# A change to a kernel

A Trainium2 kernel in raw Bass. Each change is traced through the code before it is run; then its result is given, and at the end why.

## The inputs

From the reference program:

~~~python
kernel_name = 'mk_metaformer_d1_conv_nhwc512_r2_6e2c9d'
~~~

The reference program's inputs, by name, type and shape:

~~~text
x: float32 [8, 48, 48, 256]
L0_conv_W_in: float32 [256, 1024]
L0_conv_conv_k: float32 [3, 3, 1, 512]
L0_conv_W_xproj: float32 [512, 40]
L0_conv_W_dt: float32 [8, 512]
L0_conv_b_dt: float32 [512]
L0_conv_A_log: float32 [16]
L0_conv_Dskip: float32 [512]
L0_conv_W_dtN: float32 [512, 16]
L0_conv_b_dtN: float32 [16]
L0_conv_ln_g: float32 [512]
L0_conv_ln_b: float32 [512]
L0_conv_W_out: float32 [512, 256]
L0_conv_b_out: float32 [256]
~~~

## The kernel

This version passes the check below. Parts that the changes do not touch are left out, as marked.

~~~python
from contextlib import ExitStack
import concourse.bass as bass
from concourse import mybir
F32 = mybir.dt.float32
I32 = mybir.dt.int32
ALU = mybir.AluOpType
ACT = mybir.ActivationFunctionType
AX_X = mybir.AxisListType.X
P = 128
IMAGES, SIDE, DM = 8, 48, 256
DI, NS, DTR = 512, 16, 8
NC = DI // P
KM = DM // P
ROWS = 8
TOK = ROWS * SIDE
KT = TOK // P
TPB = SIDE // ROWS
TILES = IMAGES * TPB
BLOCKS = DI // 32
POOL_Q = 3
QS = 4
NG = 4
STEPS = NG * QS
RING = 4
XH_TILES = 3
XLN_TILES = 3
SEM_DMA = 16
B_ROW, C_ROW = 32, 64
XP_ROWS = 96
class Tile:
    def __init__(self, b, s):
        self.b, self.s = b, s
        self.idx = b * TPB + s
        self.half = b * (TPB // 2) + s // 2
    def at(self, n):
        return Tile(self.b, self.s + n)
    def exists(self):
        return not isinstance(self.b, int) or 0 <= self.idx < TILES
    def after(self, n):
        return not isinstance(self.b, int) or self.idx >= n
    def first_of_image(self):
        return self.s % TPB == 0
    def last_of_image(self):
        return self.s % TPB == TPB - 1
# ... lines 45 to 63 left out
def build(nc, x, W_in, conv_k, W_xproj, W_dt, b_dt, A_log, Dskip, W_dtN, b_dtN, ln_g, ln_b, W_out, b_out, out):
    x_tiles = x.rearrange("b (s r) w m -> (b s) (r w) m", r=ROWS).rearrange("i (k p) m -> i p k m", p=P)
    out_tiles = out.rearrange("b (s r) w m -> (b s) (r w) m", r=ROWS).rearrange("i (k p) m -> i p k m", p=P)
    with ExitStack() as ctx:
        def sb(name, shape, dt=F32):
            return ctx.enter_context(nc.sbuf_tensor(name, shape, dt))
        def pb(name):
            return ctx.enter_context(nc.psum_tensor(name, [P, 512], F32))
        def sem(name):
            return ctx.enter_context(nc.semaphore(name))
        win = sb("win", [P, KM, 2 * DI])
        wout = sb("wout", [P, NC, DM])
        wxp = sb("wxp", [P, NG, XP_ROWS])
        wdt = sb("wdt", [DTR + 1, DI])
        wdtn = sb("wdtn", [P, NG, B_ROW + NS])
        taps = sb("taps", [P, 3, BLOCKS])
        conv_w = sb("conv_w", [P, 3, BLOCKS, 32])
        ident = sb("ident", [P, P])
        mean_w = sb("mean_w", [P, P])
        nsum = sb("nsum", [P, 32])
# ... lines 84 to 89 left out
        a4 = sb("a4", [P, QS])
        bout = sb("bout", [1, DM])
        ones_row = sb("ones_row", [1, P])
        one_c = sb("one_c", [P, 1])
# ... lines 94 to 97 left out
        score16 = sb("score16", [P, 16])
        xin = sb("xin", [P, KT, DM])
        st1 = sb("st1", [P, KT, 6])
        wait_pad1 = sb("wait_pad1", [P, 1])
# ... lines 102 to 122 left out
        sz = sb("sz", [P, NG, TOK])
        res = sb("res", [P, KT, DM])
        st2 = sb("st2", [P, KT, 6])
        mv2 = sb("mv2", [P, KT, 2])
        rs2 = sb("rs2", [P, KT])
# ... lines 128 to 146 left out
        ps_dt = ps_d + ps_c
        ps_out = [ps_w[1], ps_w[0], ps_d[1]]
        bounce = nc.dram_tensor("bounce", [2, 2, NS, TOK], F32, kind="Internal").ap()
        weights_in = sem("weights_in")
# ... lines 151 to 204 left out
        gated = sem("gated")
        out_done = sem("out_done")
        res_loaded = sem("res_loaded")
        res_added = sem("res_added")
        ln2_stat = sem("ln2_stat")
        ln2_var = sem("ln2_var")
        ln2_log = sem("ln2_log")
        ln2_rstd = sem("ln2_rstd")
# ... lines 213 to 216 left out
        WEIGHT_DMAS = 3 + 4 * 3 + NG + 1 + NC + 2 + 2 * 4 + 3
        block = ctx.enter_context(nc.Block())
        @block.sync
        def _(sp):
            def load(dst, src):
                sp.dma_start(dst, src, allow_slow_non_contiguous=True).then_inc(weights_in, SEM_DMA)
            def load_weights():
                for y in range(3):
# ... lines 225 to 251 left out
            def load_stack(t, g):
                buf = g % 2
                newest = t.at(1) if t.at(1).exists() else t
                if g == 0:
                    sp.wait_ge(xh_ready, newest.idx * NC + NC)
                if g > 1:
                    sp.wait_ge(conv_done, t.idx * NG + g - 1)
                for quad, dst_row, src_row, rows in stack_parts(t):
                    dst = xh4[32 * quad:32 * quad + 32, buf, :, dst_row:dst_row + rows, :]
                    src = zero_row[:] if src_row is None else xh[32 * g:32 * g + 32, :, src_row:src_row + rows, :]
                    sp.dma_start(dst, src).then_inc(xh4_loaded[buf], SEM_DMA)
            def load_x(t):
                if t.after(1):
                    sp.wait_ge(xt_done, t.idx * KM)
                sp.dma_start(xin[:], x_tiles[t.idx]).then_inc(xin_loaded, SEM_DMA)
# ... lines 267 to 284 left out
            def load_states(t):
# ... lines 286 to 288 left out
                if t.after(2):
                    sp.wait_ge(u_ready, t.at(-1).idx * STEPS)
                    sp.wait_ge(pool_u_ready, t.at(-1).idx * STEPS)
                    sp.wait_ge(g_ready, t.at(-1).idx * STEPS)
                    full = t.half * (4 * SEM_DMA)
                    sp.wait_ge(db4_loaded[par], full)
# ... lines 295 to 304 left out
            def load_residual(t):
                if t.after(1):
                    sp.wait_ge(out_stored, t.idx * SEM_DMA)
                sp.dma_start(res[:], x_tiles[t.idx]).then_inc(res_loaded, SEM_DMA)
            def store(t):
                sp.wait_ge(final_ready, t.idx + 1)
                sp.dma_start(out_tiles[t.idx], res[:]).then_inc(out_stored, SEM_DMA)
            def body(b):
                for s in range(TPB):
                    i = Tile(b, s)
                    load_group(i, 1)
                    if i.at(3).exists():
                        load_x(i.at(3))
                    if i.at(1).exists():
                        for g in range(NG):
                            load_stack(i.at(1), g)
                    load_group(i, 2)
                    load_group(i, 3)
                    if i.at(-2).exists():
                        store(i.at(-2))
                    if i.at(-1).exists():
                        load_residual(i.at(-1))
                    if i.at(1).exists():
                        load_group(i.at(1), 0)
                        load_states(i.at(1))
            load_x(Tile(0, 0))
            sp.dma_start(win[:], W_in.rearrange("(k p) n -> p k n", p=P)).then_inc(win_in, SEM_DMA)
# ... lines 332 to 349 left out
        def _(pe):
            def transpose_x(t, ps_free):
                pe.wait_ge(xln_ready, t.idx + 1)
                for m in range(KM):
                    ps_free(m)
                    for k in range(KT):
                        mm = pe.transpose(ps_c[m][:, k * P:(k + 1) * P], xin[:, k, m * P:(m + 1) * P], ident[:])
                    mm.then_inc(xt_done, 1)
            def project(t, c):
                if c == 0:
                    pe.wait_ge(xlnT_ready, t.idx * KM + KM)
                if c >= 2:
                    pe.wait_ge(xh_ready, t.idx * NC + c - 1)
                for m in range(KM):
                    mm = pe.matmul(ps_c[c % 2][:, 0:TOK], win[:, m, c * P:(c + 1) * P], xlnT[:, t.s % XLN_TILES, m, :],
                                   start=m == 0, stop=m == KM - 1)
                mm.then_inc(proj_done, 1)
            def conv(t, g, newest):
                if g < 2:
                    pe.wait_ge(xh_ready, newest.idx * NC + g + 3)
                else:
                    pe.wait_ge(xc_ready, t.idx * NG + g - 1)
                pe.wait_ge(xh4_loaded[g % 2], t.idx * (8 * SEM_DMA) + (g // 2 + 1) * 4 * SEM_DMA)
                for dx in range(3):
                    for c in range(NC):
                        mm = pe.matmul(ps_c[g % 2][32 * c:32 * c + 32, 0:TOK], conv_w[:, dx, NG * c + g, :],
                                       xh4[:, g % 2, c, :, dx:dx + SIDE], start=dx == 0, stop=dx == 2,
                                       skip_group_check=True)
                mm.then_inc(conv_done, 1)
            def x_project(t):
                pe.wait_ge(xc_ready, t.idx * NG + NG)
                if t.after(2):
                    pe.wait_ge(centred, t.idx - 1)
                for g in range(NG):
                    mm = pe.matmul(ps_w[0][0:XP_ROWS, 0:TOK], wxp[:, g, :], xc[:, t.s % 2, g, :],
                                   start=g == 0, stop=g == NG - 1)
                mm.then_inc(xproj_done, 1)
            def dt_project(t):
                pe.wait_ge(xp_ready, t.idx + 1)
                if t.after(1):
                    pe.wait_ge(db_ready, t.idx)
                if t.after(3):
                    pe.wait_ge(res_added, t.idx * KT - 2 * KT)
                for g in range(NG):
                    pe.matmul(ps_dt[g][:, 0:TOK], wdt[:, g * P:(g + 1) * P], xp[0:DTR + 1, :],
                              start=True, stop=True).then_inc(dtp_done, 1)
            def dtn_project(t):
                pe.wait_ge(dt_ready, t.idx * NG + NG)
                for g in range(NG):
                    mm = pe.matmul(ps_d[0][0:B_ROW + NS, 0:TOK], wdtn[:, g, :], dt[:, g, :],
                                   start=g == 0, stop=g == NG - 1)
                mm.then_inc(dtn_done, 1)
            def sum_states(i, st):
                g, q = st // QS, st % QS
                bank = ps_y[g % 2]
                if q == 0:
                    if i.after(1) or g > 1:
                        pe.wait_ge(y_ready, i.idx * NG + g - 1)
                    pe.wait_ge(x4_loaded[g % 2], i.idx * (8 * SEM_DMA) + (g // 2 + 1) * 4 * SEM_DMA)
                    for c in range(NC):
                        mm = pe.matmul(bank[32 * c:32 * c + 32, 0:TOK], skip_w[:, g, c, :], x4[:, g % 2, c, :],
                                       start=True, stop=False, skip_group_check=True)
                    mm.then_inc(skip_added, QS)
                pe.wait_ge(g_ready, i.idx * STEPS + st + 1)
                for c in range(NC):
                    mm = pe.matmul(bank[32 * c:32 * c + 32, 0:TOK], nsum[:], uhg[:, st % RING, c, :],
                                   start=False, stop=q == QS - 1, skip_group_check=True)
                mm.then_inc(g_used, 1)
            def y_mean(t):
                pe.wait_ge(y_ready, t.idx * NG + NG)
                pe.wait_ge(sz_ready, t.idx * NG + NG)
                if t.after(1):
                    pe.wait_ge(res_added, t.idx * KT - KT + 2)
                for g in range(NG):
                    mm = pe.matmul(ps_w[0][:, 0:TOK], mean_w[:], y[:, t.s % 2, g, :], start=g == 0, stop=g == NG - 1)
                mm.then_inc(mean_done, 1)
            def y_var(t, lo, hi):
                if lo == 0:
                    pe.wait_ge(sz_ready, t.idx * NG + 3)
                    if t.after(1):
                        pe.wait_ge(res_added, t.idx * KT - KT + 1)
                for g in range(lo, hi):
                    pe.wait_ge(squared, t.idx * NG + g + 1)
                    pe.matmul(ps_w[1][:, 0:TOK], mean_w[:], sq[:, g, :],
                              start=g == 0, stop=g == NG - 1).then_inc(sq_used, 1)
            def z_project(t, g):
                bank = ps_w[1 - g % 2]
                if g == 0:
                    pe.wait_ge(xlnT_ready, t.idx * KM + KM)
                    if t.after(1):
                        pe.wait_ge(rstd_ready, t.idx)
                elif g == 1:
                    if t.at(1).exists():
                        pe.wait_ge(xp_ready, t.idx + 2)
                    if t.after(1):
# ... lines 445 to 447 left out
                for m in range(KM):
                    mm = pe.matmul(bank[:, 0:TOK], win[:, m, DI + g * P:DI + (g + 1) * P],
                                   xlnT[:, t.s % XLN_TILES, m, :], start=m == 0, stop=m == KM - 1)
                mm.then_inc(z_done, 1)
            def out_project(t, k):
                nxt = t.at(1)
                if k == 0:
                    pe.wait_ge(gated, t.idx * NG + NG)
                    pe.wait_ge(rstd_ready, t.idx + 1)
                    if nxt.exists():
                        pe.wait_ge(sz_ready, nxt.idx * NG + 3)
                elif k == 1:
                    pe.wait_ge(centred, t.idx + 1)
                    if nxt.exists():
                        pe.wait_ge(sz_ready, nxt.idx * NG + 4)
                else:
                    if t.after(1):
                        pe.wait_ge(res_added, t.idx * KT)
                    if nxt.at(1).exists():
                        pe.wait_ge(dt_ready, nxt.idx * NG + NG + 2)
                for g in range(NG):
                    pe.matmul(ps_out[k][:, 0:DM], y[:, t.s % 2, g, k * P:(k + 1) * P], wout[:, g, :],
                              start=g == 0, stop=False)
                pe.matmul(ps_out[k][:, 0:DM], ones_row[:], bout[:], start=False, stop=True).then_inc(out_done, 1)
            def body(b):
                for s in range(TPB):
                    i = Tile(b, s)
                    prev, nxt, ahead = i.at(-1), i.at(1), i.at(3)
                    for st in range(STEPS):
                        if nxt.exists():
                            if st == 7:
                                x_project(nxt)
                            if st == 8:
                                dt_project(nxt)
                        if st == 10:
                            z_project(i, 0)
                            z_project(i, 1)
                        if prev.exists() and st == 14:
                            out_project(prev, 0)
                            out_project(prev, 1)
                        if ahead.exists() and st == 15:
                            project(ahead, 2)
                            project(ahead, 3)
                        if st >= 2:
                            sum_states(i, st - 2)
                        elif prev.exists():
                            sum_states(prev, st + STEPS - 2)
                        if nxt.exists():
                            if 1 <= st <= NG:
                                conv(nxt, st - 1, nxt.at(1) if nxt.at(1).exists() else nxt)
                            if st == 12:
                                dtn_project(nxt)
                        if ahead.exists() and st == 12:
                            transpose_x(ahead, lambda m: pe.wait_ge(dt_ready, nxt.idx * NG + 3 + m))
                        if st == 11:
                            z_project(i, 2)
                            z_project(i, 3)
                        if prev.exists():
                            if st == 2:
                                y_mean(prev)
                            if st == 5:
                                y_var(prev, 0, NG)
                            if st == 14:
                                out_project(prev, 2)
                        if ahead.exists() and st == 13:
                            project(ahead, 0)
                            project(ahead, 1)
            def start_tile(t, ps_free):
                transpose_x(t, ps_free)
                for c in range(NC):
                    project(t, c)
# ... lines 519 to 535 left out
            body(IMAGES - 1)
            last = Tile(IMAGES - 1, TPB - 1)
            sum_states(last, STEPS - 2)
            sum_states(last, STEPS - 1)
            y_mean(last)
            y_var(last, 0, NG)
            for k in range(KT):
                out_project(last, k)
        @block.scalar
        def _(act):
            def decay(i, st):
                g, q = st // QS, st % QS
                if q == 0:
                    act.wait_ge(dt4_loaded[g % 2], i.idx * (8 * SEM_DMA) + (g // 2 + 1) * 4 * SEM_DMA)
                if i.after(1) or st > 1:
                    act.wait_ge(h_ready, i.idx * STEPS + st - 1)
                act.activation(a[:, st % 2], dt4[:, g % 2], ACT.Exp, scale=a4[:, q:q + 1]).then_inc(a_ready, 1)
            def ln1_log_var(t):
                act.wait_ge(ln1_var, t.idx + 1)
                if t.after(1):
                    act.wait_ge(xln_ready, t.idx)
                act.activation(rs1[:], mv1[:, :, 1], ACT.Ln, bias=eps1[:]).then_inc(ln1_log, 1)
            def ln1_scale(t):
                act.wait_ge(ln1_log, t.idx + 1)
                act.activation(rs1[:], rs1[:], ACT.Exp, scale=-0.5).then_inc(ln1_rstd, 1)
            def ln2_scale(t):
                act.wait_ge(ln2_var, t.idx + 1)
                if t.after(1):
                    act.wait_ge(final_ready, t.idx)
                act.activation(rs2[:], mv2[:, :, 1], ACT.Ln, bias=eps2[:]).then_inc(ln2_log, 1)
                act.wait_ge(ln2_log, t.idx + 1)
                act.activation(rs2[:], rs2[:], ACT.Exp, scale=-0.5).then_inc(ln2_rstd, 1)
            def copy_xlnT(t):
                for m in range(KM):
                    act.wait_ge(xt_done, t.idx * KM + m + 1)
                    if t.after(3) and m == 0:
                        act.wait_ge(z_done, t.idx * NG - 2 * NG)
                    act.activation(xlnT[:, t.s % XLN_TILES, m, :], ps_c[m][:, 0:TOK], ACT.Copy).then_inc(xlnT_ready, 1)
            def copy_xh(t, c):
                act.wait_ge(proj_done, t.idx * NC + c + 1)
                if t.after(3) and c == 0:
                    for n in range(2):
                        act.wait_ge(xh4_loaded[n], t.idx * (8 * SEM_DMA) - 8 * SEM_DMA)
                slot = t.s % XH_TILES
                act.activation(xh[:, c, slot * ROWS:(slot + 1) * ROWS, 1:1 + SIDE],
                               ps_c[c % 2][:, 0:TOK].rearrange("p (r w) -> p r w", r=ROWS), ACT.Copy) \
                   .then_inc(xh_ready, 1)
            def copy_xc(t, g):
                act.wait_ge(conv_done, t.idx * NG + g + 1)
                if t.after(2) and g == 0:
                    for n in range(2):
                        act.wait_ge(x4_loaded[n], t.idx * (8 * SEM_DMA) - 8 * SEM_DMA)
                act.activation(xc[:, t.s % 2, g, :], ps_c[g % 2][:, 0:TOK], ACT.Copy).then_inc(xc_ready, 1)
            def copy_xp(t):
                act.wait_ge(xproj_done, t.idx + 1)
                if t.after(1):
                    act.wait_ge(dtp_done, t.idx * NC)
                    act.wait_ge(db_ready, t.idx)
                    act.wait_ge(bounced, t.idx * (2 * SEM_DMA))
                act.activation(xp[:], ps_w[0][0:XP_ROWS, 0:TOK], ACT.Identity, bias=xp_one[:]).then_inc(xp_ready, 1)
            def softplus_abs(t, g):
                act.wait_ge(dtp_done, t.idx * NG + g + 1)
                if t.after(1) and g == 0:
                    for n in range(2):
                        act.wait_ge(dt4_loaded[n], t.idx * (8 * SEM_DMA))
                    act.wait_ge(dtn_done, t.idx)
                act.activation(dt[:, g, :], ps_dt[g][:, 0:TOK], ACT.Abs).then_inc(sp_abs, 1)
            def softplus_exp(t, g):
                act.wait_ge(sp_abs, t.idx * NG + g + 1)
                act.activation(dt[:, g, :], dt[:, g, :], ACT.Exp, scale=-1.0).then_inc(sp_exp, 1)
            def softplus_log(t, g):
                act.wait_ge(sp_exp, t.idx * NG + g + 1)
                act.activation(dt[:, g, :], dt[:, g, :], ACT.Ln, bias=one_c[:]).then_inc(sp_log, 1)
            def copy_y(i, g):
                act.wait_ge(g_used, i.idx * STEPS + QS * (g + 1))
                if i.after(2) and g == 0:
                    act.wait_ge(out_done, i.idx * KT - KT)
                act.activation(y[:, i.s % 2, g, :], ps_y[g % 2][:, 0:TOK], ACT.Copy).then_inc(y_ready, 1)
            def square(t, g):
                if g == 0:
                    act.wait_ge(centred, t.idx + 1)
                    if t.after(1):
                        act.wait_ge(sq_used, t.idx * NG)
                act.activation(sq[:, g, :], y[:, t.s % 2, g, :], ACT.Square).then_inc(squared, 1)
            def y_log_var(t):
                act.wait_ge(sq_used, t.idx * NG + NG)
                if t.after(1):
                    act.wait_ge(normed, t.idx * NG)
                act.activation(rstd[:], ps_w[1][:, 0:TOK], ACT.Ln, bias=eps2[:]).then_inc(var_log, 1)
            def y_scale(t):
                act.wait_ge(var_log, t.idx + 1)
                act.activation(rstd[:], rstd[:], ACT.Exp, scale=-0.5).then_inc(rstd_ready, 1)
            def gate(t, g):
                if t.after(1) and g == 0:
                    act.wait_ge(gated, t.idx * NG)
                act.wait_ge(z_done, t.idx * NG + g + 1)
                act.activation(sz[:, g, :], ps_w[1 - g % 2][:, 0:TOK], ACT.Silu).then_inc(sz_ready, 1)
            def body(b):
                for s in range(TPB):
                    i = Tile(b, s)
                    prev, nxt, ahead = i.at(-1), i.at(1), i.at(3)
                    for st in range(STEPS):
                        decay(i, st)
                        if st == 0 and i.after(1) and i.at(2).exists():
                            copy_xh(i.at(2), 2)
                            copy_xh(i.at(2), 3)
                        if nxt.exists():
                            if 3 <= st < 3 + NG:
                                copy_xc(nxt, st - 3)
                            if st == 8:
                                copy_xp(nxt)
                        if prev.exists():
                            if st == 1 and i.after(2):
                                ln2_scale(i.at(-2))
                            if st == 2:
                                copy_y(prev, 3)
                            if st == 5:
                                for g in range(NG):
                                    square(prev, g)
                            if st == 7:
                                y_log_var(prev)
                                y_scale(prev)
                        if st in (6, 10, 14):
                            copy_y(i, (st - 6) // 4)
                        if st == 9 and nxt.exists():
                            for g in range(NG):
                                softplus_abs(nxt, g)
                            for g in range(NG):
                                softplus_exp(nxt, g)
                        if st == 10:
                            if nxt.exists():
                                for g in range(NG):
                                    softplus_log(nxt, g)
                            if ahead.exists():
                                ln1_log_var(ahead)
                                ln1_scale(ahead)
                        if st == 11:
                            gate(i, 0)
                            gate(i, 1)
                        if st == 12:
                            gate(i, 2)
                            gate(i, 3)
                        if ahead.exists():
                            if st == 13:
                                copy_xlnT(ahead)
                            if st == 15:
                                copy_xh(ahead, 0)
                                copy_xh(ahead, 1)
            def ln1(t):
                ln1_log_var(t)
                ln1_scale(t)
            def copy_tile(t):
                copy_xlnT(t)
                for c in range(NC):
                    copy_xh(t, c)
# ... lines 691 to 697 left out
            act.activation(a4[:], a4[:], ACT.Exp).then_inc(a_exp, 1)
            t = Tile(0, 0)
            for g in range(NG):
                copy_xc(t, g)
            act.wait_ge(nsum_set, 7)
            copy_xp(t)
            for g in range(NG):
                softplus_abs(t, g)
            for g in range(NG):
                softplus_exp(t, g)
            for g in range(NG):
                softplus_log(t, g)
            ln1(Tile(0, 2))
            copy_tile(Tile(0, 2))
            act.wait_ge(masks_set, 2)
            body(0)
            with act.Fori(1, IMAGES - 1) as b:
                body(b)
            body(IMAGES - 1)
            last = Tile(IMAGES - 1, TPB - 1)
            ln2_scale(last.at(-1))
            copy_y(last, 3)
            for g in range(NG):
                square(last, g)
            y_log_var(last)
            y_scale(last)
            ln2_scale(last)
        FFN = 14
        @block.vector
        def _(dve):
            def step_input(i, st):
                g, q = st // QS, st % QS
                if q == 0:
                    dve.wait_ge(x4_loaded[g % 2], i.idx * (8 * SEM_DMA) + (g // 2 + 1) * 4 * SEM_DMA)
                if st == 0:
                    dve.wait_ge(db4_loaded[i.s % 2], i.half * (4 * SEM_DMA) + 4 * SEM_DMA)
                if i.after(1) or st >= RING:
                    dve.wait_ge(g_used, i.idx * STEPS + st - RING + 1)
                dve.tensor_tensor(uhg[:, st % RING], x4[:, g % 2],
                                  db4[:, i.s % 2, q:q + 1, :].broadcast_to([P, NC, TOK]), ALU.mult) \
                   .then_inc(u_ready, 2 if q == POOL_Q - 1 else 1)
            def recur(i, st):
                g, q = st // QS, st % QS
                if q == POOL_Q:
                    dve.wait_ge(pool_u_ready, i.idx * STEPS + QS * (g + 1))
                else:
                    dve.wait_ge(u_ready, i.idx * STEPS + st + (2 if q == POOL_Q - 1 else 1))
                dve.wait_ge(a_ready, i.idx * STEPS + st + 1)
                if not i.first_of_image():
                    dve.wait_ge(carry_saved, i.idx * STEPS - STEPS + st + 1)
                for c in range(NC):
                    h0 = 0.0 if i.first_of_image() else carry[:, st, c:c + 1]
                    ins = dve.tensor_tensor_scan(uhg[:, st % RING, c, :], a[:, st % 2, c, :], uhg[:, st % RING, c, :],
                                                 h0, ALU.mult, ALU.add)
                ins.then_inc(h_ready, 1)
            def ln1_stats(t):
                dve.wait_ge(xin_loaded, t.idx * SEM_DMA + SEM_DMA)
                for k in range(KT):
                    ins = dve.bn_stats(st1[:, k, :], xin[:, k, :])
                ins.then_inc(ln1_stat, 1)
            def ln1_aggregate(t):
                dve.wait_ge(ln1_stat, t.idx + 1)
                dve.memset(wait_pad1[:], 0.0)
                for k in range(KT):
                    ins = dve.bn_aggr(mv1[:, k, :], st1[:, k, :])
                ins.then_inc(ln1_var, 1)
            def ln1_apply(t):
                dve.wait_ge(ln1_var, t.idx + 1)
                dve.wait_ge(ln1_rstd, t.idx + 1)
                for k in range(KT):
                    ins = dve.tensor_scalar(xin[:, k, :], xin[:, k, :], mv1[:, k, 0:1], rs1[:, k:k + 1],
                                            ALU.subtract, ALU.mult)
                ins.then_inc(xln_ready, 1)
            def finish_dt(t, g):
                dve.wait_ge(sp_log, t.idx * NG + g + 1)
                dve.scalar_tensor_tensor(dt[:, g, :], ps_dt[g][:, 0:TOK], 0.0, dt[:, g, :],
                                         ALU.max, ALU.add).then_inc(dt_ready, 1)
            def make_db(t):
                dve.wait_ge(dtn_done, t.idx + 1)
                dve.wait_ge(xp_ready, t.idx + 1)
                if t.after(1):
                    dve.wait_ge(bounced, t.idx * (2 * SEM_DMA))
                rows = slice(B_ROW, B_ROW + NS)
                dve.scalar_tensor_tensor(dbt[rows, :], ps_d[0][rows, 0:TOK], bdtn[rows, :], xp[rows, :],
                                         ALU.add, ALU.mult).then_inc(db_ready, 1)
            def centre(t):
                dve.wait_ge(mean_done, t.idx + 1)
                ys = y[:, t.s % 2]
                mean = ps_w[0][:, 0:TOK].unsqueeze(1).broadcast_to([P, NG, TOK])
                dve.tensor_tensor(ys, ys, mean, ALU.subtract).then_inc(centred, 1)
            def norm(t, g):
                if g == 0:
                    dve.wait_ge(rstd_ready, t.idx + 1)
                    dve.wait_ge(centred, t.idx + 1)
                ys = y[:, t.s % 2, g, :]
                dve.scalar_tensor_tensor(ys, ys, gam[:, g:g + 1], rstd[:], ALU.mult, ALU.mult).then_inc(normed, 1)
            def gate_y(t, g):
                dve.wait_ge(normed, t.idx * NG + g + 1)
                dve.wait_ge(sz_ready, t.idx * NG + g + 1)
                ys = y[:, t.s % 2, g, :]
                dve.scalar_tensor_tensor(ys, ys, bet[:, g:g + 1], sz[:, g, :], ALU.add, ALU.mult).then_inc(gated, 1)
            def add_residual(t, k):
                if k == 0:
                    dve.wait_ge(res_loaded, t.idx * SEM_DMA + SEM_DMA)
                dve.wait_ge(out_done, t.idx * KT + k + 1)
                dve.tensor_tensor(res[:, k, :], res[:, k, :], ps_out[k][:, 0:DM], ALU.add).then_inc(res_added, 1)
            def ln2_stats(t):
                dve.wait_ge(res_added, t.idx * KT + KT)
                for k in range(KT):
                    ins = dve.bn_stats(st2[:, k, :], res[:, k, :])
                ins.then_inc(ln2_stat, 1)
            def ln2_aggregate(t):
                dve.wait_ge(ln2_stat, t.idx + 1)
                dve.memset(wait_pad2[:], 0.0)
                for k in range(KT):
                    ins = dve.bn_aggr(mv2[:, k, :], st2[:, k, :])
                ins.then_inc(ln2_var, 1)
            def ffn_stage(t, n):
                if n == 0:
                    dve.wait_ge(ln2_rstd, t.idx + 1)
                    dve.wait_ge(ln2_var, t.idx + 1)
                else:
                    dve.wait_ge(ffn, t.idx * FFN + n)
                if n == 0:
                    for k in range(KT):
                        dve.tensor_scalar(hot[:, k, :], res[:, k, 0:64], mv2[:, k, 0:1], rs2[:, k:k + 1],
                                          ALU.subtract, ALU.mult)
                    dve.tensor_scalar(sc1[:], rs2[:], 1.0, None, ALU.add)
                    ins = dve.tensor_tensor(sc2[:], rs2[:], mv2[:, :, 0], ALU.mult)
                elif n == 1:
                    for k in range(KT):
                        dve.tensor_scalar(res[:, k, :], res[:, k, :], sc1[:, k:k + 1], sc2[:, k:k + 1],
                                          ALU.mult, ALU.subtract)
                    ins = dve.tensor_scalar(hot[:], hot[:], 0.5, None, ALU.is_gt)
                elif n == 2:
                    for w in range(3):
                        dve.tensor_tensor(score[:, :, w, :], hot[:, :, 32 + 8 * w:48 + 8 * w],
                                          score16[:].unsqueeze(1).broadcast_to([P, KT, 16]), ALU.mult)
                    ins = dve.tensor_tensor(amp[:], hot[:, :, 39], hot[:, :, 40], ALU.max)
                elif n == 3:
                    dve.scalar_tensor_tensor(amp[:], amp[:], 2.0, hot[:, :, 0], ALU.mult, ALU.mult)
                    ins = dve.tensor_reduce(best[:], score[:], AX_X, ALU.max)
                elif n == 4:
                    ins = dve.tensor_scalar(found[:], best[:], 0.0, None, ALU.is_gt)
                elif n == 5:
                    ins = dve.tensor_scalar(best[:], best[:], -1.0, 16.0, ALU.mult, ALU.add)
                elif n == 6:
                    ins = dve.tensor_tensor(nib[:], best[:], found[:], ALU.mult)
                elif n == 7:
                    ins = dve.scalar_tensor_tensor(val[:], nib[:, :, 1], 16.0, nib[:, :, 0], ALU.mult, ALU.add)
                elif n == 8:
                    dve.tensor_tensor(shl[:], val[:], nib[:, :, 2], ALU.logical_shift_left)
                    ins = dve.tensor_tensor(shr[:], val[:], nib[:, :, 2], ALU.logical_shift_right)
                elif n == 9:
                    ins = dve.tensor_single_scalar(shl[:], shl[:], 255, ALU.bitwise_and)
                elif n == 10:
                    ins = dve.tensor_tensor(dif[:], shl[:], shr[:], ALU.subtract)
                elif n == 11:
                    ins = dve.tensor_tensor(dif[:], dif[:], hot[:, :, 39], ALU.mult)
                elif n == 12:
                    ins = dve.tensor_tensor(resi[:], dif[:], shr[:], ALU.add)
                elif n == 13:
                    dve.tensor_single_scalar(rnib[:, :, 0], resi[:], 15, ALU.bitwise_and)
                    ins = dve.tensor_single_scalar(rnib[:, :, 1], resi[:], 4, ALU.logical_shift_right)
                ins.then_inc(ffn, 1)
            def ffn_mark(t):
                dve.wait_ge(ffn, t.idx * FFN + FFN)
                for w in range(2):
                    ins = dve.tensor_tensor(hots[:, :, w, :], rnib[:, :, w:w + 1].broadcast_to([P, KT, 16]),
                                            idx16[:].unsqueeze(1).broadcast_to([P, KT, 16]), ALU.is_equal)
                ins.then_inc(marked, 1)
            def ffn_weigh(t):
                dve.wait_ge(marked, t.idx * 3 + 1)
                for w in range(2):
                    ins = dve.tensor_tensor(hots[:, :, w, :], hots[:, :, w, :],
                                            amp[:].unsqueeze(2).broadcast_to([P, KT, 16]), ALU.mult)
                ins.then_inc(marked, 1)
            def ffn_add_low(t):
                dve.wait_ge(marked, t.idx * 3 + 2)
                dve.tensor_tensor(res[:, :, 64:80], res[:, :, 64:80], hots[:, :, 0, :], ALU.add).then_inc(marked, 1)
            def ffn_add_high(t):
                dve.wait_ge(marked, t.idx * 3 + 3)
                dve.tensor_tensor(res[:, :, 72:88], res[:, :, 72:88], hots[:, :, 1, :], ALU.add) \
                   .then_inc(final_ready, 1)
            def body(b):
                for s in range(TPB):
                    i = Tile(b, s)
                    before, prev, nxt, ahead = i.at(-2), i.at(-1), i.at(1), i.at(3)
                    for st in range(STEPS):
                        if st + 1 < STEPS and (st + 1) % QS != POOL_Q:
                            step_input(i, st + 1)
                        if before.exists():
                            if 2 <= st < 9:
                                ffn_stage(before, 2 * st - 4)
                            if st == 9:
                                ffn_mark(before)
                            if st == 10:
                                ffn_add_low(before)
                        if prev.exists():
                            if st == 4:
                                centre(prev)
                            if st == 8:
                                for g in range(NG):
                                    norm(prev, g)
                            if st == 10:
                                for g in range(NG):
                                    gate_y(prev, g)
                            if st == 15:
                                add_residual(prev, 0)
                                add_residual(prev, 1)
                        if nxt.exists():
                            if st == 11:
                                for g in range(NG):
                                    finish_dt(nxt, g)
                            if st == 13:
                                make_db(nxt)
                        if ahead.exists():
                            if st == 6:
                                ln1_stats(ahead)
                            if st == 7:
                                ln1_aggregate(ahead)
                        recur(i, st)
                        if before.exists():
                            if 2 <= st < 9:
                                ffn_stage(before, 2 * st - 3)
                            if st == 9:
                                ffn_weigh(before)
                            if st == 10:
                                ffn_add_high(before)
                        if ahead.exists() and st == 10:
                            ln1_apply(ahead)
                        if prev.exists() and st == 15:
                            add_residual(prev, 2)
                            ln2_stats(prev)
                            ln2_aggregate(prev)
                    if nxt.exists():
                        step_input(nxt, 0)
            def finish(t):
                for n in range(FFN):
                    ffn_stage(t, n)
                ffn_mark(t)
                ffn_weigh(t)
                ffn_add_low(t)
                ffn_add_high(t)
            dve.memset(wxp[:], 0.0).then_inc(zeros_set, 1)
            dve.memset(wdtn[:], 0.0).then_inc(zeros_set, 1)
            dve.memset(zero_row[:], 0.0)
            dve.memset(taps[96:P], 0.0).then_inc(zeros_set, 1)
            dve.memset(xh4[96:P], 0.0)
            dve.memset(xh[:, :, :, 0:1], 0.0)
            dve.memset(xh[:, :, :, SIDE + 1:SIDE + 2], 0.0).then_inc(pads_set, 1)
            dve.memset(mean_w[:], 1.0 / DI)
            dve.memset(ones_row[:], 1.0)
            dve.memset(one_c[:], 1.0)
            dve.memset(eps1[:], 1e-6)
# ... lines 953 to 964 left out
                for c in range(NC):
                    ins = dve.tensor_scalar(skip_w[:, g, c, :], nsum[:], dskip4[:, g, c:c + 1], 0.25,
                                            ALU.mult, ALU.mult)
            ins.then_inc(masks_set, 1)
            dve.wait_ge(a_exp, 1)
            dve.tensor_scalar(a4[:], a4[:], -1.0, None, ALU.mult).then_inc(masks_set, 1)
            dve.wait_ge(idx_set, 2)
            ln1_stats(Tile(0, 2))
            ln1_aggregate(Tile(0, 2))
            t = Tile(0, 0)
            for g in range(NG):
                finish_dt(t, g)
            ln1_apply(Tile(0, 2))
            make_db(t)
            step_input(t, 0)
            body(0)
            with dve.Fori(1, IMAGES - 1) as b:
                body(b)
            body(IMAGES - 1)
            last = Tile(IMAGES - 1, TPB - 1)
            finish(last.at(-1))
            centre(last)
            for g in range(NG):
                norm(last, g)
            for g in range(NG):
                gate_y(last, g)
            for k in range(KT):
                add_residual(last, k)
            ln2_stats(last)
            ln2_aggregate(last)
            finish(last)
        @block.gpsimd
        def _(pool):
            def weigh(i, st):
                q = st % QS
                pool.wait_ge(h_ready, i.idx * STEPS + st + 1)
                if st == 0:
                    pool.wait_ge(c4_loaded[i.s % 2], i.half * (4 * SEM_DMA) + 4 * SEM_DMA)
                slot = uhg[:, st % RING]
                pool.tensor_tensor(carry[:, st, :], slot[:, :, TOK - 1], one_nc[:], ALU.mult).then_inc(carry_saved, 1)
                pool.wait_ge(carry_saved, i.idx * STEPS + st + 1)
                pool.tensor_tensor(slot, slot, c4[:, i.s % 2, q:q + 1, :].broadcast_to([P, NC, TOK]), ALU.mult) \
                    .then_inc(g_ready, 1)
            def pool_input(i, g):
                st = QS * g + POOL_Q
                pool.wait_ge(x4_loaded[g % 2], i.idx * (8 * SEM_DMA) + (g // 2 + 1) * 4 * SEM_DMA)
                pool.wait_ge(db4_loaded[i.s % 2], i.half * (4 * SEM_DMA) + 4 * SEM_DMA)
                if i.after(1) or st >= RING:
                    pool.wait_ge(g_used, i.idx * STEPS + st - RING + 1)
                pool.tensor_tensor(uhg[:, st % RING], x4[:, g % 2],
                                   db4[:, i.s % 2, POOL_Q:POOL_Q + 1, :].broadcast_to([P, NC, TOK]), ALU.mult) \
                    .then_inc(pool_u_ready, QS)
            def body(b):
                for s in range(TPB):
                    for st in range(STEPS):
                        if st % QS == POOL_Q - 2:
                            pool_input(Tile(b, s), st // QS)
                        weigh(Tile(b, s), st)
            pool.memset(one_nc[:], 1.0)
            pool.memset(ident[:], 0.0).then_inc(ident_set, 1)
            pool.wait_ge(ident_set, 1)
            pool.affine_select(out=ident[:], in_=ident[:], compare_op=ALU.not_equal, fill=1.0, base=0,
                               pattern=[[-1, P]], channel_multiplier=1).then_inc(ident_set, 1)
            pool.memset(nsum[:], 0.0).then_inc(nsum_set, 1)
# ... lines 1029 to 1036 left out
            pool.iota(idx16[:], pattern=[[1, 16]], base=0, channel_multiplier=0,
                      allow_small_or_imprecise_dtypes=True).then_inc(idx_set, 1)
            pool.iota(score16[:], pattern=[[-1, 16]], base=16, channel_multiplier=0,
                      allow_small_or_imprecise_dtypes=True).then_inc(idx_set, 1)
            body(0)
            with pool.Fori(1, IMAGES - 1) as b:
                body(b)
            body(IMAGES - 1)
_INS = ['x', 'L0_conv_W_in', 'L0_conv_conv_k', 'L0_conv_W_xproj', 'L0_conv_W_dt', 'L0_conv_b_dt', 'L0_conv_A_log',
        'L0_conv_Dskip', 'L0_conv_W_dtN', 'L0_conv_b_dtN', 'L0_conv_ln_g', 'L0_conv_ln_b', 'L0_conv_W_out',
        'L0_conv_b_out']
_OUTS = [((IMAGES, SIDE, SIDE, DM), 'float32')]
def kernel(**inputs):
# ... lines 1050 to 1052 left out
    from concourse.bass_utils import run_bass_kernel_spmd as _run
    nc = _bacc.Bacc("TRN2", target_bir_lowering=False, num_devices=1)
    arrays, args = {}, []
    for name in _INS:
        a = _np.ascontiguousarray(inputs[name])
        arrays[f"in_{name}_dram"] = a
        args.append(nc.dram_tensor(f"in_{name}_dram", a.shape, _mybir.dt.from_np(a.dtype), kind="ExternalInput").ap())
    for i, (shape, dtype) in enumerate(_OUTS):
        dt = _mybir.dt.from_np(_np.dtype(dtype))
        args.append(nc.dram_tensor(f"out_{i}_dram", shape, dt, kind="ExternalOutput").ap())
# ... lines 1063 to 1067 left out
~~~

## The check

Each version is built for the chip and then run in the instruction-level simulator with its race detector on. The run must end, and the outputs must be finite and agree with the reference within bounds. A version can fail by a data race, a semaphore race, a deadlock, NaN or inf, wrong values, a read of memory that it has not written, or a refusal by the build. The simulator fills memory that was never written with NaN and refuses most reads of bytes that still belong to an earlier tile.

## Change 1, to the kernel above

~~~diff
--- before.py
+++ after.py
@@ -465,9 +465,12 @@
                         pe.wait_ge(res_added, t.idx * KT)
                     if nxt.at(1).exists():
                         pe.wait_ge(dt_ready, nxt.idx * NG + NG + 2)
+                if k == 0:
+                    pe.wait_ge(res_loaded, t.idx * SEM_DMA + SEM_DMA)
+                pe.matmul(ps_out[k][:, 0:DM], ident[:], res[:, k, :], start=True, stop=False)
                 for g in range(NG):
                     pe.matmul(ps_out[k][:, 0:DM], y[:, t.s % 2, g, k * P:(k + 1) * P], wout[:, g, :],
-                              start=g == 0, stop=False)
+                              start=False, stop=False)
                 pe.matmul(ps_out[k][:, 0:DM], ones_row[:], bout[:], start=False, stop=True).then_inc(out_done, 1)
             def body(b):
                 for s in range(TPB):
@@ -558,6 +561,10 @@
             def ln1_scale(t):
                 act.wait_ge(ln1_log, t.idx + 1)
                 act.activation(rs1[:], rs1[:], ACT.Exp, scale=-0.5).then_inc(ln1_rstd, 1)
+            def copy_res(t):
+                for k in range(KT):
+                    act.wait_ge(out_done, t.idx * KT + k + 1)
+                    act.activation(res[:, k, :], ps_out[k][:, 0:DM], ACT.Copy).then_inc(res_added, 1)
             def ln2_scale(t):
                 act.wait_ge(ln2_var, t.idx + 1)
                 if t.after(1):
@@ -639,13 +646,15 @@
                         if st == 0 and i.after(1) and i.at(2).exists():
                             copy_xh(i.at(2), 2)
                             copy_xh(i.at(2), 3)
+                        if st == 15 and prev.exists():
+                            copy_res(prev)
                         if nxt.exists():
                             if 3 <= st < 3 + NG:
                                 copy_xc(nxt, st - 3)
                             if st == 8:
                                 copy_xp(nxt)
                         if prev.exists():
-                            if st == 1 and i.after(2):
+                            if st == 2 and i.after(2):
                                 ln2_scale(i.at(-2))
                             if st == 2:
                                 copy_y(prev, 3)
@@ -721,6 +730,7 @@
                 square(last, g)
             y_log_var(last)
             y_scale(last)
+            copy_res(last)
             ln2_scale(last)
         FFN = 14
         @block.vector
@@ -796,13 +806,10 @@
                 dve.wait_ge(sz_ready, t.idx * NG + g + 1)
                 ys = y[:, t.s % 2, g, :]
                 dve.scalar_tensor_tensor(ys, ys, bet[:, g:g + 1], sz[:, g, :], ALU.add, ALU.mult).then_inc(gated, 1)
-            def add_residual(t, k):
-                if k == 0:
-                    dve.wait_ge(res_loaded, t.idx * SEM_DMA + SEM_DMA)
-                dve.wait_ge(out_done, t.idx * KT + k + 1)
-                dve.tensor_tensor(res[:, k, :], res[:, k, :], ps_out[k][:, 0:DM], ALU.add).then_inc(res_added, 1)
             def ln2_stats(t):
                 dve.wait_ge(res_added, t.idx * KT + KT)
+                if t.after(1):
+                    dve.wait_ge(ln2_var, t.idx)
                 for k in range(KT):
                     ins = dve.bn_stats(st2[:, k, :], res[:, k, :])
                 ins.then_inc(ln2_stat, 1)
@@ -887,11 +894,11 @@
                         if st + 1 < STEPS and (st + 1) % QS != POOL_Q:
                             step_input(i, st + 1)
                         if before.exists():
-                            if 2 <= st < 9:
-                                ffn_stage(before, 2 * st - 4)
-                            if st == 9:
+                            if 3 <= st < 10:
+                                ffn_stage(before, 2 * st - 6)
+                            if st == 10:
                                 ffn_mark(before)
-                            if st == 10:
+                            if st == 11:
                                 ffn_add_low(before)
                         if prev.exists():
                             if st == 4:
@@ -902,9 +909,6 @@
                             if st == 10:
                                 for g in range(NG):
                                     gate_y(prev, g)
-                            if st == 15:
-                                add_residual(prev, 0)
-                                add_residual(prev, 1)
                         if nxt.exists():
                             if st == 11:
                                 for g in range(NG):
@@ -918,18 +922,17 @@
                                 ln1_aggregate(ahead)
                         recur(i, st)
                         if before.exists():
-                            if 2 <= st < 9:
-                                ffn_stage(before, 2 * st - 3)
-                            if st == 9:
+                            if 3 <= st < 10:
+                                ffn_stage(before, 2 * st - 5)
+                            if st == 10:
                                 ffn_weigh(before)
-                            if st == 10:
+                            if st == 11:
                                 ffn_add_high(before)
                         if ahead.exists() and st == 10:
                             ln1_apply(ahead)
-                        if prev.exists() and st == 15:
-                            add_residual(prev, 2)
-                            ln2_stats(prev)
-                            ln2_aggregate(prev)
+                        if before.exists() and st == 0:
+                            ln2_stats(before)
+                            ln2_aggregate(before)
                     if nxt.exists():
                         step_input(nxt, 0)
             def finish(t):
@@ -982,14 +985,14 @@
                 body(b)
             body(IMAGES - 1)
             last = Tile(IMAGES - 1, TPB - 1)
+            ln2_stats(last.at(-1))
+            ln2_aggregate(last.at(-1))
             finish(last.at(-1))
             centre(last)
             for g in range(NG):
                 norm(last, g)
             for g in range(NG):
                 gate_y(last, g)
-            for k in range(KT):
-                add_residual(last, k)
             ln2_stats(last)
             ln2_aggregate(last)
             finish(last)
~~~

### Trace

1. Hunks in order.
 - PE `out_project`: adds a `res_loaded` wait at k == 0 and an `ident` × `res[:, k, :]` matmul with start=True into `ps_out[k]` (`ps_w[1]`, `ps_w[0]`, `ps_d[1]`). The wout matmuls become start=False.
 - ACT: new `copy_res`, which waits on `out_done`, copies `ps_out[k]` to `res[:, k, :]` and increments `res_added`.
 - ACT body: `copy_res(prev)` at st 15. `ln2_scale(i-2)` moves from st 1 to st 2.
 - ACT tail: `copy_res(last)` before `ln2_scale(last)`.
 - DVE: `add_residual` removed, and `ln2_stats` gains a `ln2_var` wait.
 - DVE body: ffn stages move from st 2..8 to 3..9, mark/weigh to 10, adds to 11. `ln2_stats`/`ln2_aggregate` move from prev at st 15 to before at st 0.
 - DVE tail: stats and aggregate of last-1 added, `add_residual(last)` removed.

2. Is the new matmul right in value and legal? `ident` is [128,128] F32 and `res[:, k, :]` is [128,256] F32, both in SBUF. The output is 256 fp32 columns, 1 KiB of a 2 KiB bank. lhsT.T @ rhs gives res itself, tokens on partitions, matching `y[..., k*128:(k+1)*128]` as stationary for the other terms. The sum is res + y·wout + bout, which the old add produced. The first matmul has start=True and all later ones start=False, so bits are cleared once and the rest accumulate. No other group opens in that bank between them, since PE issues the six matmuls consecutively.

3. Is `ident` written first? Pool's memset and `affine_select` raise `ident_set` to 2. The PE prologue lines are left out, but `transpose_x` already uses `ident[:]` for earlier tiles, long before `out_project(0, 0)` in tile 1.

4. Who writes `res` before PE reads it? SP `load_residual(t)` increments `res_loaded` by 16. PE waits for 16t+16 at k == 0; k = 1, 2 follow on the same queue. For t = 0 the wait is 16, for t = 47 it is 768. Load t+1 waits `out_stored` >= 16(t+1), which follows `final_ready`, DVE's stats, `res_added`, `out_done` and PE's wait. Only one load can be in flight, so the count is exact and no later increment can meet an earlier wait.

5. Can ACT overwrite `res[:, k, :]` while PE reads it? `copy_res` waits `out_done` >= 3t+k+1, incremented by the bias matmul, the last of the group. Per the Trainium skill's TensorE page, matmuls start and complete in program order, so the ident matmul has finished reading. The ACT write is also after the load, through PE's wait. DVE reads after `res_added` >= 3t+3. That closes both directions.

6. PSUM banks with ACT as the new reader. `ps_w[1]` (k = 0) is next written by `y_var(t+1)`, which waits `res_added` >= 3(t+1)-3+1 = 3t+1. `ps_w[0]` (k = 1): `y_mean(t+1)` waits 3t+2. `x_project` follows it on PE and waits `centred`. `ps_d[1]` (k = 2): `dt_project(t+3)` waits 3(t+3)-6 = 3t+3. `copy_res` increments in k order as before, so each wait names the same bank's copy. Before the writes: k = 0 waits `sz_ready` at nxt·4+3 and `rstd_ready`; k = 1 waits `centred` and `sz_ready` +4; k = 2 waits `dt_ready` +2. All stand above the new matmul.

7. Does PE's `res_loaded` wait at st 14 close a cycle? In tile i it needs load i-1, hence store i-2, hence `final_ready` >= i-1, from `ffn_add_high` at DVE st 11 after `recur(i, 11)`. DVE st 11 needs `step_input(i, 12)`: `g_used` >= 16i+9, given by `sum_states(i, 8)` at PE st 10. `recur(i, 11)` needs Pool's input of group 2, which waits `g_used` >= 16i+8, and ACT `decay(i, 11)`. `finish_dt(i+1)` needs ACT st 9 and 10 and `dtp_done` from PE st 8. All lie before PE st 14. SP has `load_group(i, 3)` ahead of the store; its body is left out, but DVE's `step_input(i, 12)` already needs that load and it precedes the store in SP order.

8. ACT st 15: `decay(i, 15)`, then `copy_res(prev)` waiting PE's three groups of st 14, then `copy_xh(ahead, 0)`. PE `project(ahead, 2)` at st 15 waits for that copy, but `out_project(prev, 2)` is already issued at st 14. Its own wait `res_added` >= 3(i-1) was met by ACT at st 15 of tile i-1. `sum_states(i, 12)` between them needs `h_ready` of step 12: DVE st 12 has no wait on later ACT work, and ACT's `decay(i, 12)` precedes st 15. No cycle.

9. LN2 chain. DVE at st 0 of tile i, after `recur(i, 0)`, waits `res_added` >= 3(i-2)+3, given by ACT in tile i-1 st 15, ahead of `decay(i, 0)`. ACT st 2: `decay(i, 2)` waits h count 16i+1, then `ln2_scale(i-2)` waits `ln2_var` >= i-1 from st 0 and `final_ready` >= i-2 from tile i-1 st 11. DVE st 3 waits `ln2_rstd` before `recur(i, 3)`; ACT needs nothing from DVE st 3 for it. For i = 2 both conditions (`after(2)`, `before.exists()`) first hold, with tile 0 in both.

10. `mv2`, `rs2`, `st2` reuse: the aggregate of i-2 at st 0 overwrites `mv2` after DVE's stage 0 of i-3, which waited `ln2_rstd`, so ACT's read of `mv2` is over. `rs2` is rewritten only after `final_ready` of the previous tile. `st2` is behind the new `ln2_var` wait at t.idx, value t, already reached by the previous aggregate.

11. FFN shift: st 3..9 gives n = 0,2..12 before `recur` and 1,3..13 after it, all 14 in order. Mark and weigh come at 10, low and high at 11. The `marked` and `ffn` counts per tile are unchanged at 3 and 14.

12. Waits removed with `add_residual`: `res_loaded` and `out_done` on DVE. DVE's later accesses to `res` follow `res_added` through ACT and PE. DVE's in-place writes to `y` follow ACT `copy_y`, which holds its own `out_done` wait 3i-3, then `mean_done`. Nothing else leaned on them.

13. Tail. ACT: `copy_res(46)` in the last body, `ln2_scale(46)`, `copy_y`, squares, `y_scale`, `copy_res(47)`, `ln2_scale(47)`. DVE: stats 46, aggregate 46, finish 46, then centre 47. `finish(46)` needs only `ln2_scale(46)`, which waits `final_ready` >= 46 from tile 45 at st 11. PE `out_project(47, 0)` needs load 47 after store 46 after `finish(46)`, which DVE runs first. SP's tail lines are left out, but the removed DVE add needed the same load.

14. Weighing: no fault was found. The riskiest new access is ACT's write of `res[:, k, :]` over PE's moving operand, closed by `act.wait_ge(out_done, t.idx * KT + k + 1)`; the riskiest wait is PE's `res_loaded` at st 14, closed by the DVE st 11 placement. Remaining doubt lies in rounding of the residual through the array and in unprinted SP lines. The forecast is a pass.

Verdict before the run: it passes the check (chance of passing: 86 in 100).

### Result

The version passed the check.

## Why change 1 passed

A near version failed with a data race:

~~~text
PsumBankConflict: PSUM bank conflict (core 0): Activation READ(ps_w1) and the earlier DVE READ(ps_w1) both use PSUM bank 7, partitions 0-31, and nothing orders them: the earlier instruction is DVE instruction #259 and engine Activation is only synchronized with DVE instructions through #254.
Prior Instruction I-10473 : DVE BNStats wait:S[out_done]>=3 out=[dt.float32@st2_set:[[18, 128], [1, 6]]] in=[dt.float32@ps_w1_set:[[512, 128], [1, 256]]] 
Current Instruction I-7400 : ACT Activation wait:S[out_done]>=1 out=[dt.float32@res_set:[[768, 128], [1, 256]]] in=[dt.float32@ps_w1_set:[[512, 128], [1, 256]], 0, 1, 0] func=ActivationFunctionType.Copy  update:S[res_added]++1
~~~

From that version to this one (the hunks that bear on the fault; 8 others are left out):

~~~diff
--- before.py
+++ after.py
@@ -811,9 +808,9 @@
                 dve.scalar_tensor_tensor(ys, ys, bet[:, g:g + 1], sz[:, g, :], ALU.add, ALU.mult).then_inc(gated, 1)
             def ln2_stats(t):
-                dve.wait_ge(out_done, t.idx * KT + KT)
+                dve.wait_ge(res_added, t.idx * KT + KT)
                 if t.after(1):
                     dve.wait_ge(ln2_var, t.idx)
                 for k in range(KT):
-                    ins = dve.bn_stats(st2[:, k, :], ps_out[k][:, 0:DM])
+                    ins = dve.bn_stats(st2[:, k, :], res[:, k, :])
                 ins.then_inc(ln2_stat, 1)
             def ln2_aggregate(t):
~~~

The weakest place is the finished sum in `ps_out[k]`, which both the residual copy and the LN2 statistics need. Here only ACT reads that sum from PSUM: `act.activation(res[:, k, :], ps_out[k][:, 0:DM], ACT.Copy)`. DVE takes its statistics from SBUF with `dve.bn_stats(st2[:, k, :], res[:, k, :])`, behind `dve.wait_ge(res_added, t.idx * KT + KT)`, so all three copies have finished.

The near version read `ps_out[k][:, 0:DM]` in `ln2_stats` behind `out_done` alone. Its message shows this pair: DVE BNStats with `wait:S[out_done]>=3` and ACT Activation with `wait:S[out_done]>=1`, both reading `ps_w1`, bank 7. Each waits for PE and neither for the other; ACT was synchronized with DVE only through #254, while the read was #259.

The deciding rule is that two engines may not access one PSUM bank and quadrant unordered, two reads included. The message applies it, and the Trainium skill's PSUM page states it for the chip, where colliding reads mostly return wrong data (not run). PE's later writes to the three banks are held by the `res_added` waits in `y_var`, `y_mean`, `dt_project` and `out_project`.

The trace in hindsight. The forecast was right. Step 5 decided it: "DVE reads after `res_added` >= 3t+3" is the order the near version lacked. Step 6 adds the waits of PE's next writers, 3t+1, 3t+2 and 3t+3, and these recount correctly. It lists PE as the bank's other user and does not spell out that DVE no longer reads the finished sum from PSUM, the point the near version turned on. Steps 3, 7 and 13 touch left-out lines: the PE prologue, `load_group` and SP's tail. The pass settles step 14's doubts about residual rounding and the unprinted SP lines for the simulator run; a chip run is not run.

To carry over. When a PSUM result gains a second consumer on another engine, check that the two reads of the bank are ordered with each other, since a shared wait on the producer does not do it. Having one engine evacuate the bank and the other read the SBUF copy behind that copy's semaphore is such an order.
